# Four-layer graph network with adjacency aggregation, attention and layer normalisation

A Trainium2 kernel in raw Bass, and a series of changes to it. Each change is traced through the code, then its result is given.

The kernel keeps all 22 row tiles of `x` in `xrow` and runs four layers over them, streaming the adjacency rows through the two slots of `arow`. In each layer the tensor engine projects the turned rows by a weight, the scalar engine writes the high fp16 half of the result to `v16` and the vector engine writes the low half. The second phase turns adjacency or probability groups, splits them the same way into `pT`, multiplies them with `v16`, and updates and normalises each row tile. Layers 0 and 3 aggregate the adjacency itself, and layers 1 and 2 form attention probabilities in `arow`. Semaphores order every hand-over between engines, and `end_phase` joins four engines with a drain and a count on `phase_done`.

## The inputs

The reference program's inputs, by name, type and shape:

~~~text
x: float32 [2708, 512]
adj: float32 [2708, 2708]
L0_gnn_W: float32 [512, 512]
L0_gnn_b: float32 [512]
L1_gnn_W_Q: float32 [512, 512]
L1_gnn_W_K: float32 [512, 512]
L1_gnn_W_V: float32 [512, 512]
L2_gnn_Wq: float32 [512, 512]
L2_gnn_bq: float32 [512]
L2_gnn_Wk: float32 [512, 512]
L2_gnn_bk: float32 [512]
L2_gnn_Wv: float32 [512, 512]
L2_gnn_bv: float32 [512]
L3_gnn_W: float32 [512, 512]
L3_gnn_b: float32 [512]
~~~

## The kernel

This version passes the check below.

~~~python
from contextlib import ExitStack
import concourse.bass as bass
from concourse import mybir
F32 = mybir.dt.float32
F16 = mybir.dt.float16
BF16 = mybir.dt.bfloat16
I32 = mybir.dt.int32
ACT = mybir.ActivationFunctionType
ALU = mybir.AluOpType
AX = mybir.AxisListType
RMAX = bass.bass_isa.ReduceOp.max
P = 128
N = 2708
D = 512
KD = D // P
TILES = -(-N // P)
NP = TILES * P
TAIL = N - (TILES - 1) * P
CHUNKS = -(-N // 512)
RING = 4
HALF = 3
X_BITS, W_TOP, M_TOP, P_BITS = 10, 14, 13, 14
V_SHIFT = 2.0 ** -(9 + X_BITS)
EXP_MASK = 0x7F800000
LN_EPS = 1e-5
DEG_EPS = 1e-8
RSQRT_D = float(D) ** -0.5
FIRST, LAST = 2, TILES - 2
def width(c):
    return min(512, N - 512 * c)
def blocks(g):
    return range(4 * g, min(4 * g + 4, TILES))
def at_least(engine, semaphore, value):
    if not isinstance(value, int) or value > 0:
        engine.wait_ge(semaphore, value)
def over_tiles(engine, body, first=0, end=TILES):
    for t in range(first, FIRST):
        body(t, t % 2)
    with engine.Fori(FIRST, LAST - 1, 2) as t:
        body(t, 0)
        body(t + 1, 1)
    for t in range(LAST, end):
        body(t, t % 2)
def graph_layers(nc, x, adj, w0, b0, wq1, wk1, wv1, wq2, bq2, wk2, bk2, wv2, bv2, w3, b3, out):
    split_dram = nc.dram_tensor("split_weights", [6, P, 2 * KD * D], F16, kind="Internal").ap()
    V0, V1, V2, V3, M1, M2 = range(6)
    LAYERS = range(4)
    is_attention = [False, True, True, False]
    ctx = ExitStack()
    with ctx:
        def sb(name, shape, dt=F32):
            return ctx.enter_context(nc.sbuf_tensor(name, shape, dt))
        def sem(name):
            return ctx.enter_context(nc.semaphore(name))
        xrow = sb("xrow", [P, TILES, D])
        xT = sb("xT", [P, 2, KD, NP], F16)
        v16 = sb("v16", [P, 2, TILES, D], F16)
        arow = sb("arow", [P, 2, NP])
        pT = sb("pT", [P, RING, 2, 512], F16)
        qT = sb("qT", [P, 2, 2, KD, P], F16)
        w16 = sb("w16", [P, 2, KD, D], F16)
        m16 = sb("m16", [P, 2, KD, D], F16)
        junk = sb("junk", [P, N], BF16)
        bias = sb("bias", [P, 3, D])
        ubk = sb("ubk", [P, D])
        y = sb("y", [P, D])
        upd = sb("upd", [P, D])
        x_stage = [y, upd]
        ident = sb("ident", [P, P])
        bcol = sb("bcol", [P, 2, KD])
        bk_wide = sb("bk_wide", [P, KD, P])
        ones = sb("ones", [P, P])
        mhalf = sb("mhalf", [P, TILES])
        amax = sb("amax", [P, 8])
        bound = sb("bound", [P, 8])
        scale = sb("scale", [P, 8])
        inv = sb("inv", [P, 8])
        amax0 = sb("amax0", [P, 3])
        bound0 = sb("bound0", [P, 3])
        scale0 = sb("scale0", [P, 3])
        inv0 = sb("inv0", [P, 3])
        vq = sb("vq", [P, KD + 1])
        deg = sb("deg", [P, TILES])
        rabs = sb("rabs", [P, TILES])
        dis = sb("dis", [P, TILES])
        count = sb("count", [P, TILES])
        invdeg = sb("invdeg", [P, TILES])
        kz = sb("kz", [P, TILES])
        kout = sb("kout", [P, TILES])
        kself = sb("kself", [P, TILES])
        tmp = sb("tmp", [P, TILES])
        const = sb("const", [P, 4])
        rowsum = sb("rowsum", [P, 2])
        negmax = sb("negmax", [P, 2])
        cmax = sb("cmax", [P, 2, CHUNKS])
        tiny = sb("tiny", [P, 8])
        st6 = sb("st6", [P, 6])
        mv = sb("mv", [P, 2])
        vareps = sb("vareps", [P, 1])
        rstd = sb("rstd", [P, 1])
        whole = [xT[:, :, :, :].rearrange("p h k n -> p (h k n)").bitcast(F32),
                 v16[:, :, :, :].rearrange("p h t n -> p (h t n)").bitcast(F32),
                 m16[:, :, :, :].rearrange("p h k n -> p (h k n)").bitcast(F32)]
        def slot(i):
            at = KD * D * (i % 5)
            return whole[i // 5][:, at:at + KD * D]
        def slot3(i):
            return slot(i).rearrange("p (k n) -> p k n", k=KD)
        WQ1, WK1, WQ1T, WK1T, WQ2, WK2, W0, W0T, WV1, WV2, W3 = range(11)
        M1_SLOT, M2_SLOT, WV2T = WQ1, WK1, WQ1T
        final = [W0T, WV1, WV2T, W3, M1_SLOT, M2_SLOT]
        bank = [ctx.enter_context(nc.psum_tensor(f"bank{i}", [P, 512], F32)) for i in range(8)]
        score_bank, turn_bank, out_bank, q_bank = bank[0:3], bank[3:5], bank[5:7], bank[7]
        w_in = [sem(f"w_in{i}") for i in range(11)]
        small_in = sem("small_in")
        x_in = sem("x_in")
        a0_in = [sem(f"a0_in{i}") for i in range(2)]
        pads_zero = sem("pads_zero")
        constants_set = sem("constants_set")
        ident_zero = sem("ident_zero")
        ident_set = sem("ident_set")
        job_done = sem("job_done")
        job_taken = sem("job_taken")
        bounds_set = sem("bounds_set")
        bounds_all = sem("bounds_all")
        dve_step = sem("dve_step")
        scales_set = sem("scales_set")
        split_hi = sem("split_hi")
        split_lo = sem("split_lo")
        split_stored = sem("split_stored")
        summed_abs = sem("summed_abs")
        summed = sem("summed")
        pow_wanted = sem("pow_wanted")
        pow_done = sem("pow_done")
        phase_done = sem("phase_done")
        out_stored = sem("out_stored")
        w16_in = [None] + [sem(f"L{l}_w16_in") for l in (1, 2, 3)]
        m16_in = [None] + [sem(f"L{l}_m16_in") for l in (1, 2)]
        class Layer:
            def __init__(self, l):
                def named(what):
                    return sem(f"L{l}_{what}")
                self.x_staged = named("x_staged")
                self.x_turned = named("x_turned")
                self.xT_hi = named("xT_hi")
                self.xT_lo = named("xT_lo")
                self.v_ready = named("v_ready")
                self.v_hi = named("v_hi")
                self.v_lo = named("v_lo")
                self.a_in = [[named(f"a_in{s}{h}") for h in range(2)] for s in range(2)]
                self.group_turned = named("group_turned")
                self.group_hi = named("group_hi")
                self.group_lo = named("group_lo")
                self.group_used = named("group_used")
                self.out_taken = named("out_taken")
                self.norm_step = named("norm_step")
                self.var_ready = named("var_ready")
                self.rstd_ready = named("rstd_ready")
                self.row_done = named("row_done")
                if is_attention[l]:
                    self.q_ready = named("q_ready")
                    self.q_hi = named("q_hi")
                    self.q_lo = named("q_lo")
                    self.q_step = named("q_step")
                    self.scores_ready = named("scores_ready")
                    self.scores_taken = named("scores_taken")
                    self.max_step = named("max_step")
                    self.rowmax_ready = named("rowmax_ready")
                    self.probs_ready = named("probs_ready")
                if l == 0:
                    self.counted = named("counted")
        L = [Layer(l) for l in LAYERS]
        block = ctx.enter_context(nc.Block())
        def end_phase(engine, phase):
            engine.drain().then_inc(phase_done, 1)
            engine.wait_ge(phase_done, 4 * phase)
        def cols3(ap):
            return ap.rearrange("p (k n) -> p k n", k=KD)
        @block.sync
        def _(sp):
            for i, w in ((WQ1, wq1), (WK1, wk1), (WQ2, wq2), (WK2, wk2), (WV2, wv2), (W0, w0), (WV1, wv1), (W3, w3)):
                sp.dma_start(slot3(i), w.rearrange("(k p) n -> p k n", p=P)).then_inc(w_in[i], 16)
            sp.dma_start(bcol[:, 0, :], bq2.rearrange("(k p) -> p k", p=P), allow_slow_non_contiguous=True).then_inc(small_in, 16)
            sp.dma_start(bcol[:, 1, :], bk2.rearrange("(k p) -> p k", p=P), allow_slow_non_contiguous=True).then_inc(small_in, 16)
            for i, b in enumerate((b0, bv2, b3)):
                sp.dma_start(bias[:, i, :], b.partition_broadcast(P)).then_inc(small_in, 16)
            sp.wait_ge(pads_zero, 3)
            sp.dma_start(xrow[:, 0:TILES - 1, :],
                         x[0:N - TAIL, :].rearrange("(t p) n -> p t n", p=P)).then_inc(x_in, 16)
            sp.dma_start(xrow[0:TAIL, TILES - 1, :], x[N - TAIL:N, :]).then_inc(x_in, 16)
            for t in range(2):
                sp.dma_start(arow[:, t, 0:N], adj[t * P:(t + 1) * P, :]).then_inc(a0_in[t], 16)
            def first_row(t):
                return t * P if isinstance(t, int) else sp.snap(t * P)
            def first_pass(t, s):
                row0 = first_row(t)
                at_least(sp, summed_abs, t - 1)
                at_least(sp, summed, t - 1)
                if isinstance(t, int) and t == TILES - 1:
                    sp.dma_start(arow[0:TAIL, s, 0:N], adj[N - TAIL:N, :]).then_inc(a0_in[s], 16)
                else:
                    sp.dma_start(arow[:, s, 0:N], adj[bass.ds(row0, P), :]).then_inc(a0_in[s], 16)
            for n, which in enumerate((M1, M2, V1, V2, V3)):
                sp.wait_ge(split_lo, n + 1)
                sp.dma_start(split_dram[which], w16[:, :, :, :].rearrange("p h k n -> p (h k n)"))\
                    .then_inc(split_stored, 16)
            over_tiles(sp, first_pass, first=FIRST)
            for l in LAYERS:
                def load(t, s, l=l):
                    me = L[l]
                    rows = TAIL if isinstance(t, int) and t == TILES - 1 else P
                    row0 = first_row(t)
                    for h, (c0, c1) in enumerate(((0, 512 * HALF), (512 * HALF, N))):
                        if isinstance(t, int) and t < 2:
                            if l == 0:
                                sp.wait_ge(summed_abs, TILES - 1 + t)
                                sp.wait_ge(summed, TILES - 1 + t)
                            else:
                                sp.wait_ge(L[l - 1].group_turned, CHUNKS * (TILES - 2 + t) + (HALF, CHUNKS)[h])
                            if l == 1:
                                sp.wait_ge(L[0].counted, TILES - 1 + t)
                        else:
                            if l == 0:
                                sp.wait_ge(me.group_lo, (t - 1) * CHUNKS)
                            else:
                                sp.wait_ge(me.group_turned, (t - 2) * CHUNKS + (HALF, CHUNKS)[h])
                        sp.dma_start(arow[0:rows, s, c0:c1], adj[bass.ds(row0, rows), c0:c1])\
                            .then_inc(me.a_in[s][h], 16)
                def store(t):
                    rows = TAIL if isinstance(t, int) and t == TILES - 1 else P
                    row0 = first_row(t)
                    sp.wait_ge(L[3].row_done, t + 1)
                    if isinstance(t, int):
                        sp.dma_start(out[t * P:t * P + rows, :], xrow[0:rows, t, :]).then_inc(out_stored, 16)
                    else:
                        sp.dma_start(out[bass.ds(row0, P), :],
                                     xrow[:, bass.ds(t, 1), :].rearrange("p a n -> p (a n)"))\
                            .then_inc(out_stored, 16)
                load(0, 0)
                load(1, 1)
                if l < 3:
                    sp.wait_ge(phase_done, 4 * (2 + 2 * l))
                    sp.dma_start(w16[:, :, :, :].rearrange("p h k n -> p (h k n)"), split_dram[V0 + l + 1])\
                        .then_inc(w16_in[l + 1], 16)
                    over_tiles(sp, load, first=FIRST)
                    if is_attention[l + 1]:
                        sp.wait_ge(phase_done, 4 * (3 + 2 * l))
                        sp.dma_start(m16[:, :, :, :].rearrange("p h k n -> p (h k n)"), split_dram[M1 + l])\
                            .then_inc(m16_in[l + 1], 16)
                else:
                    for t in range(2, 4):
                        load(t, t % 2)
                    with sp.Fori(4, LAST - 1, 2) as t:
                        for j in range(2):
                            load(t + j, j)
                            store(t + (j - 4))
                    for t in range(LAST, TILES):
                        load(t, t % 2)
                    for t in range(LAST - 4, TILES):
                        store(t)
            sp.wait_ge(out_stored, 16 * TILES)
        @block.gpsimd
        def _(pool):
            nc.gpsimd.memset(ident[:, :], 0.0).then_inc(ident_zero, 1)
            pool.wait_ge(ident_zero, 1)
            nc.gpsimd.affine_select(out=ident[:, :], in_=ident[:, :], compare_op=ALU.not_equal, fill=1.0,
                                    base=0, pattern=[[-1, P]], channel_multiplier=1).then_inc(ident_set, 1)
            nc.gpsimd.memset(mhalf[:, :], -0.5).then_inc(constants_set, 1)
            nc.gpsimd.memset(ones[:, :], 1.0).then_inc(constants_set, 1)
            pool.wait_ge(bounds_set, 1)
            nc.gpsimd.partition_all_reduce(bound[:, 0:7], amax[:, 0:7], P, RMAX).then_inc(bounds_all, 1)
            pool.wait_ge(constants_set, 1)
            pool.wait_ge(pow_wanted, 1)
            nc.gpsimd.tensor_tensor(dis[:, :], tmp[:, :], mhalf[:, :], ALU.pow).then_inc(pow_done, 1)
            pool.wait_ge(bounds_set, 2)
            nc.gpsimd.partition_all_reduce(bound0[:, :], amax0[:, :], P, RMAX).then_inc(bounds_all, 1)
            end_phase(pool, 1)
            for l in LAYERS:
                def stage(t, s):
                    at_least(pool, L[l].x_turned, t - 1)
                    nc.gpsimd.tensor_copy(x_stage[s][:, :], xrow[:, bass.ds(t, 1), :].rearrange("p a n -> p (a n)"))\
                        .then_inc(L[l].x_staged, 1)
                over_tiles(pool, stage)
                end_phase(pool, 2 + 2 * l)
                with pool.Fori(0, TILES) as t:
                    pool.wait_ge(L[l].var_ready, t + 1)
                    nc.gpsimd.tensor_tensor(rstd[:, :], vareps[:, :], mhalf[:, 0:1], ALU.pow)\
                        .then_inc(L[l].rstd_ready, 1)
                end_phase(pool, 3 + 2 * l)
        @block.tensor
        def _(pe):
            job = [0]
            def begin_job():
                at_least(pe, job_taken, job[0] - 7)
                b = bank[job[0] % 8]
                job[0] += 1
                return b
            def turn_weights(i):
                pe.wait_ge(w_in[i], 16)
                for o in range(KD):
                    b = begin_job()
                    for k in range(KD):
                        last = nc.tensor.transpose(b[:, k * P:(k + 1) * P], slot3(i)[:, k, o * P:(o + 1) * P], ident[:, :])
                    last.then_inc(job_done, 1)
            def product(left, right):
                for i in range(KD):
                    b = begin_job()
                    for k in range(KD):
                        last = nc.tensor.matmul(b[:, :], slot3(left)[:, k, i * P:(i + 1) * P], slot3(right)[:, k, :],
                                                start=(k == 0), stop=(k == KD - 1))
                    last.then_inc(job_done, 1)
            pe.wait_ge(ident_set, 1)
            turn_weights(WQ1)
            turn_weights(WK1)
            pe.wait_ge(job_taken, 8)
            product(WQ1T, WK1T)
            pe.wait_ge(w_in[WQ2], 16)
            pe.wait_ge(w_in[WK2], 16)
            product(WQ2, WK2)
            pe.wait_ge(small_in, 16 * 5)
            pe.wait_ge(dve_step, 1)
            b = begin_job()
            for k in range(KD):
                last = nc.tensor.matmul(b[:, :], bk_wide[:, k, :], slot3(WQ2)[:, k, :], start=(k == 0), stop=(k == KD - 1))
            last.then_inc(job_done, 1)
            b = begin_job()
            for j in range(KD + 1):
                for k in range(KD):
                    left = slot3(WK2)[:, k, j * P:(j + 1) * P] if j < KD else bk_wide[:, k, :]
                    last = nc.tensor.matmul(b[:, j:j + 1], left, bcol[:, 0, k:k + 1], start=(k == 0), stop=(k == KD - 1))
            last.then_inc(job_done, 1)
            turn_weights(WV2)
            turn_weights(W0)
            end_phase(pe, 1)
            for l in LAYERS:
                me = L[l]
                def turn_x(t, s):
                    at_least(pe, me.xT_lo, t - 1)
                    pe.wait_ge(me.x_staged, t + 1)
                    for k in range(KD):
                        last = nc.tensor.transpose(turn_bank[s][:, k * P:(k + 1) * P],
                                                   x_stage[s][:, k * P:(k + 1) * P], ident[:, :])
                    last.then_inc(me.x_turned, 1)
                def project(t, s):
                    if not (isinstance(t, int) and t == TILES - 1):
                        turn_x(t + 1, 1 - s)
                    pe.wait_ge(me.xT_lo, t + 1)
                    at_least(pe, me.v_lo, t - 1)
                    n = 0
                    for xh, wh in ((0, 0), (0, 1), (1, 0)):
                        for k in range(KD):
                            last = nc.tensor.matmul(out_bank[s][:, :], xT[:, xh, k, bass.ds(t * P, P)],
                                                    w16[:, wh, k, :], start=(n == 0), stop=(n == 3 * KD - 1))
                            n += 1
                    last.then_inc(me.v_ready, 1)
                def turn_group(t, s, g):
                    G = t * CHUNKS + g
                    at_least(pe, me.group_lo, G - 1)
                    if is_attention[l]:
                        if g == 0:
                            pe.wait_ge(me.probs_ready, t + 1)
                    elif g in (0, HALF):
                        pe.wait_ge(me.a_in[s][g // HALF], (t - s) * 8 + 16)
                    b = turn_bank[g % 2]
                    for n, k in enumerate(blocks(g)):
                        last = nc.tensor.transpose(b[:, n * P:(n + 1) * P], arow[:, s, k * P:(k + 1) * P], ident[:, :])
                    last.then_inc(me.group_turned, 1)
                def use_group(t, s, g):
                    G = t * CHUNKS + g
                    r = (2 * s + g) % RING
                    if g == 0:
                        at_least(pe, me.out_taken, t - 1)
                    pe.wait_ge(me.group_lo, G + 1)
                    for n, k in enumerate(blocks(g)):
                        for ph, vh in ((0, 0), (0, 1), (1, 0)):
                            last = nc.tensor.matmul(out_bank[s][:, :], pT[:, r, ph, n * P:(n + 1) * P], v16[:, vh, k, :],
                                                    start=(k == 0 and ph + vh == 0), stop=(k == TILES - 1 and ph == 1))
                    last.then_inc(me.group_used, 1)
                def query(t, s):
                    at_least(pe, me.q_lo, t)
                    for j in range(KD):
                        n = 0
                        for mh, xh in ((0, 0), (0, 1), (1, 0)):
                            for k in range(KD):
                                last = nc.tensor.matmul(q_bank[:, j * P:(j + 1) * P], m16[:, mh, k, j * P:(j + 1) * P],
                                                        xT[:, xh, k, bass.ds(t * P, P)], start=(n == 0), stop=(n == 3 * KD - 1))
                                n += 1
                    last.then_inc(me.q_ready, 1)
                def scores(t, s, c):
                    if c == 0:
                        pe.wait_ge(me.q_lo, t + 1)
                    at_least(pe, me.scores_taken, t * CHUNKS + c - 2)
                    n, w = 0, width(c)
                    for qh, xh in ((0, 0), (0, 1), (1, 0)):
                        for k in range(KD):
                            last = nc.tensor.matmul(score_bank[c % 3][:, 0:w], qT[:, s, qh, k, :],
                                                    xT[:, xh, k, 512 * c:512 * c + w], start=(n == 0), stop=(n == 3 * KD - 1))
                            n += 1
                    last.then_inc(me.scores_ready, 1)
                def rows(t, s):
                    last_tile = isinstance(t, int) and t == TILES - 1
                    if is_attention[l]:
                        for c in range(CHUNKS):
                            if not last_tile:
                                if c == CHUNKS - 1:
                                    turn_group(t, s, 0)
                                scores(t + 1, 1 - s, c)
                                if c == 2 and not (isinstance(t, int) and t >= LAST):
                                    query(t + 2, s)
                        if last_tile:
                            turn_group(t, s, 0)
                    for g in range(CHUNKS):
                        if g + 1 < CHUNKS:
                            turn_group(t, s, g + 1)
                        elif not is_attention[l] and not last_tile:
                            turn_group(t + 1, 1 - s, 0)
                        use_group(t, s, g)
                if l:
                    pe.wait_ge(w16_in[l], 16)
                turn_x(0, 0)
                over_tiles(pe, project)
                end_phase(pe, 2 + 2 * l)
                if is_attention[l]:
                    pe.wait_ge(m16_in[l], 16)
                    query(0, 0)
                    query(1, 1)
                    for c in range(CHUNKS):
                        scores(0, 0, c)
                else:
                    turn_group(0, 0, 0)
                over_tiles(pe, rows)
                end_phase(pe, 3 + 2 * l)
        @block.scalar
        def _(act):
            job = [0]
            def take_job(dst, factor=1.0):
                act.wait_ge(job_done, job[0] + 1)
                b = bank[job[0] % 8]
                job[0] += 1
                nc.scalar.activation(dst, b[:, 0:dst.shape[-1]], ACT.Copy, scale=factor).then_inc(job_taken, 1)
            for i in (WQ1T, WK1T):
                for o in range(KD):
                    take_job(slot3(i)[:, o, :])
            for i in (M1_SLOT, M2_SLOT):
                for o in range(KD):
                    take_job(slot3(i)[:, o, :], RSQRT_D)
            take_job(ubk[:, :], RSQRT_D)
            take_job(vq[:, :], RSQRT_D)
            for i in (WV2T, W0T):
                for o in range(KD):
                    take_job(slot3(i)[:, o, :])
            act.wait_ge(scales_set, 1)
            for n, which in enumerate((M1, M2, V1, V2, V3, V0)):
                if n:
                    act.wait_ge(split_stored, 16 * n)
                if which in (V1, V3):
                    act.wait_ge(w_in[final[which]], 16)
                nc.scalar.activation(w16[:, 0, :, :].rearrange("p k n -> p (k n)"), slot(final[which]), ACT.Copy,
                                     scale=scale[:, which:which + 1]).then_inc(split_hi, 1)
            def sum_abs(t, s):
                act.wait_ge(a0_in[s], (t - s) * 8 + 16)
                at_least(act, summed_abs, t)
                nc.scalar.activation(junk[:, :], arow[:, s, 0:N], ACT.Abs,
                                     accum_out=rabs[:, t:t + 1] if isinstance(t, int) else rabs[:, bass.ds(t, 1)])\
                    .then_inc(summed_abs, 1)
            over_tiles(act, sum_abs)
            end_phase(act, 1)
            for l in LAYERS:
                me = L[l]
                x_factor = scale0[:, 2:3] if l == 0 else 2.0 ** X_BITS
                def project(t, s):
                    act.wait_ge(me.x_turned, t + 1)
                    nc.scalar.activation(xT[:, 0, :, bass.ds(t * P, P)], cols3(turn_bank[s][:, :]), ACT.Copy,
                                         scale=x_factor).then_inc(me.xT_hi, 1)
                    act.wait_ge(me.v_ready, t + 1)
                    factor = kz[:, bass.ds(t, 1)] if l == 0 else V_SHIFT
                    nc.scalar.activation(v16[:, 0, bass.ds(t, 1), :].rearrange("p a n -> p (a n)"), out_bank[s][:, :],
                                         ACT.Copy, scale=factor).then_inc(me.v_hi, 1)
                def group_hi(t, s, g):
                    G = t * CHUNKS + g
                    r = (2 * s + g) % RING
                    act.wait_ge(me.group_turned, G + 1)
                    at_least(act, me.group_used, G - RING + 1)
                    w = P * len(blocks(g))
                    nc.scalar.activation(pT[:, r, 0, 0:w], turn_bank[g % 2][:, 0:w], ACT.Copy,
                                         scale=2.0 ** P_BITS if is_attention[l] else scale0[:, 1:2])\
                        .then_inc(me.group_hi, 1)
                def query_hi(t, s):
                    act.wait_ge(me.q_ready, t + 1)
                    at_least(act, me.scores_ready, (t - 1) * CHUNKS)
                    for j in range(KD):
                        if l == 2:
                            last = nc.scalar.activation(qT[:, s, 0, j, :], q_bank[:, j * P:(j + 1) * P], ACT.Identity,
                                                        scale=V_SHIFT, bias=vq[:, j:j + 1])
                        elif j == 0:
                            last = nc.scalar.activation(qT[:, s, 0, :, :], cols3(q_bank[:, :]), ACT.Copy, scale=V_SHIFT)
                    last.then_inc(me.q_hi, 1)
                def exps(t, s):
                    act.wait_ge(me.rowmax_ready, t + 1)
                    at_least(act, me.out_taken, t - 1)
                    nc.scalar.activation(arow[:, s, 0:N], arow[:, s, 0:N], ACT.Exp, bias=negmax[:, s:s + 1],
                                         scale=const[:, 0:1], accum_out=rowsum[:, s:s + 1]).then_inc(me.probs_ready, 1)
                def rows(t, s):
                    last_tile = isinstance(t, int) and t == TILES - 1
                    if is_attention[l] and not (isinstance(t, int) and t >= LAST):
                        query_hi(t + 2, s)
                    for g in range(CHUNKS):
                        group_hi(t, s, g)
                    if is_attention[l] and not last_tile:
                        exps(t + 1, 1 - s)
                over_tiles(act, project)
                end_phase(act, 2 + 2 * l)
                if is_attention[l]:
                    query_hi(0, 0)
                    query_hi(1, 1)
                    exps(0, 0)
                over_tiles(act, rows)
                end_phase(act, 3 + 2 * l)
        @block.vector
        def _(dve):
            steps = [0]
            def step(ins):
                ins.then_inc(dve_step, 1)
                steps[0] += 1
                dve.wait_ge(dve_step, steps[0])
            def powers(bound_, scale_, inv_, tops):
                w = len(tops)
                step(nc.vector.tensor_scalar(inv_[:, 0:w], bound_[:, 0:w], 2.0 ** -100, 2.0 ** 100, ALU.max, ALU.min))
                step(nc.vector.tensor_scalar(inv_[:, 0:w].bitcast(I32), inv_[:, 0:w].bitcast(I32), EXP_MASK, None,
                                             ALU.bitwise_and))
                step(nc.vector.reciprocal(scale_[:, 0:w], inv_[:, 0:w]))
                for i, top in enumerate(tops):
                    if top:
                        nc.vector.tensor_scalar(scale_[:, i:i + 1], scale_[:, i:i + 1], 2.0 ** top, None, ALU.mult)
                        step(nc.vector.tensor_scalar(inv_[:, i:i + 1], inv_[:, i:i + 1], 2.0 ** -top, None, ALU.mult))
            dve.wait_ge(small_in, 16 * 5)
            dve.wait_ge(constants_set, 2)
            for k in range(KD):
                last = nc.vector.tensor_scalar(bk_wide[:, k, :], ones[:, :], bcol[:, 1, k:k + 1], None, ALU.mult)
            step(last)
            nc.vector.memset(xrow[:, TILES - 1, :], 0.0).then_inc(pads_zero, 1)
            for s in range(2):
                nc.vector.memset(arow[:, s, N:NP], 0.0).then_inc(pads_zero, 1)
            for i, w in ((V0, W0), (V1, WV1), (V2, WV2), (V3, W3)):
                dve.wait_ge(w_in[w], 16)
                nc.vector.tensor_reduce(amax[:, i:i + 1], slot(w), AX.X, ALU.max, apply_absolute_value=True)
            for i, n in ((M1, 12), (M2, 16)):
                dve.wait_ge(job_taken, n)
                nc.vector.tensor_reduce(amax[:, i:i + 1], slot(final[i]), AX.X, ALU.max, apply_absolute_value=True)
            dve.wait_ge(job_taken, 18)
            step(nc.vector.tensor_reduce(amax[:, 6:7], vq[:, 0:KD], AX.X, ALU.max, apply_absolute_value=True))
            nc.vector.tensor_scalar(amax[:, 6:7], amax[:, 6:7], 2.0 ** -9, None, ALU.mult).then_inc(bounds_set, 1)
            dve.wait_ge(bounds_all, 1)
            step(nc.vector.tensor_tensor(bound[:, M2:M2 + 1], bound[:, M2:M2 + 1], bound[:, 6:7], ALU.max))
            powers(bound, scale, inv, [W_TOP] * 4 + [M_TOP] * 2)
            nc.vector.tensor_scalar(vq[:, 0:KD], vq[:, 0:KD], scale[:, M2:M2 + 1], 2.0 ** -9, ALU.mult, ALU.mult)\
                .then_inc(scales_set, 1)
            dve.wait_ge(job_taken, 26)
            for n, which in enumerate((M1, M2, V1, V2, V3, V0)):
                dve.wait_ge(split_hi, n + 1)
                nc.vector.scalar_tensor_tensor(w16[:, 1, :, :].rearrange("p k n -> p (k n)"), slot(final[which]),
                                               scale[:, which:which + 1],
                                               w16[:, 0, :, :].rearrange("p k n -> p (k n)"),
                                               ALU.mult, ALU.subtract).then_inc(split_lo, 1)
            dve.wait_ge(x_in, 32)
            nc.vector.tensor_reduce(amax0[:, 2:3], xrow[:, :, :].rearrange("p t n -> p (t n)"), AX.X, ALU.max,
                                    apply_absolute_value=True)
            def sum_row(t, s):
                dve.wait_ge(a0_in[s], (t - s) * 8 + 16)
                nc.vector.tensor_reduce(deg[:, t:t + 1] if isinstance(t, int) else deg[:, bass.ds(t, 1)],
                                        arow[:, s, 0:N], AX.X, ALU.add).then_inc(summed, 1)
            over_tiles(dve, sum_row)
            dve.wait_ge(summed, TILES)
            nc.vector.tensor_scalar(tmp[:, :], deg[:, :], DEG_EPS, None, ALU.add).then_inc(pow_wanted, 1)
            dve.wait_ge(summed_abs, TILES)
            step(nc.vector.tensor_reduce(amax0[:, 1:2], rabs[:, :], AX.X, ALU.max))
            dve.wait_ge(pow_done, 1)
            nc.vector.tensor_reduce(amax0[:, 0:1], dis[:, :], AX.X, ALU.max).then_inc(bounds_set, 1)
            dve.wait_ge(bounds_all, 2)
            powers(bound0, scale0, inv0, [0, W_TOP, W_TOP])
            step(nc.vector.tensor_scalar(kz[:, :], dis[:, :], scale0[:, 0:1], 2.0 ** -25, ALU.mult, ALU.mult))
            step(nc.vector.tensor_scalar(kout[:, :], dis[:, :], inv0[:, 0:1], inv0[:, 1:2], ALU.mult, ALU.mult))
            step(nc.vector.tensor_scalar(kout[:, :], kout[:, :], inv0[:, 2:3], inv[:, V0:V0 + 1], ALU.mult, ALU.mult))
            step(nc.vector.tensor_scalar(kout[:, :], kout[:, :], 2.0 ** 25, None, ALU.mult))
            end_phase(dve, 1)
            for l in LAYERS:
                me = L[l]
                x_factor = scale0[:, 2:3] if l == 0 else 2.0 ** X_BITS
                def row(buf, t):
                    return buf[:, t, :] if isinstance(t, int) else buf[:, bass.ds(t, 1), :].rearrange("p a n -> p (a n)")
                if is_attention[l]:
                    step(nc.vector.tensor_scalar(const[:, 0:1], inv[:, M1 + l - 1:M1 + l], 0.5, None, ALU.mult))
                    step(nc.vector.tensor_scalar(const[:, 1:2], scale[:, M1 + l - 1:M1 + l], 4.0, None, ALU.mult))
                    step(nc.vector.tensor_scalar(const[:, 2:3], inv[:, V0 + l:V0 + l + 1], 2.0 ** (9 - P_BITS), None, ALU.mult))
                if l == 3:
                    step(nc.vector.tensor_scalar(tmp[:, :], count[:, :], 1.0, None, ALU.max))
                    step(nc.vector.reciprocal(invdeg[:, :], tmp[:, :]))
                    step(nc.vector.tensor_scalar(const[:, 0:1], inv[:, V3:V3 + 1], 2.0 ** 9, None, ALU.mult))
                    step(nc.vector.tensor_scalar(kout[:, :], invdeg[:, :], inv0[:, 1:2], const[:, 0:1], ALU.mult, ALU.mult))
                    step(nc.vector.tensor_scalar(kself[:, :], invdeg[:, :], 1.0, const[:, 0:1], ALU.add, ALU.mult))
                def project(t, s):
                    dve.wait_ge(me.xT_hi, t + 1)
                    nc.vector.scalar_tensor_tensor(xT[:, 1, :, bass.ds(t * P, P)], cols3(turn_bank[s][:, :]), x_factor,
                                                   xT[:, 0, :, bass.ds(t * P, P)], ALU.mult, ALU.subtract)\
                        .then_inc(me.xT_lo, 1)
                    dve.wait_ge(me.v_hi, t + 1)
                    factor = kz[:, bass.ds(t, 1)] if l == 0 else V_SHIFT
                    nc.vector.scalar_tensor_tensor(row(v16[:, 1], t), out_bank[s][:, :], factor, row(v16[:, 0], t),
                                                   ALU.mult, ALU.subtract).then_inc(me.v_lo, 1)
                def group_lo(t, s, g):
                    G = t * CHUNKS + g
                    r = (2 * s + g) % RING
                    dve.wait_ge(me.group_hi, G + 1)
                    w = P * len(blocks(g))
                    nc.vector.scalar_tensor_tensor(pT[:, r, 1, 0:w], turn_bank[g % 2][:, 0:w],
                                                   2.0 ** P_BITS if is_attention[l] else scale0[:, 1:2],
                                                   pT[:, r, 0, 0:w], ALU.mult, ALU.subtract).then_inc(me.group_lo, 1)
                def query_lo(t, s):
                    dve.wait_ge(me.q_hi, t + 1)
                    if l == 2:
                        for j in range(KD):
                            last = nc.vector.tensor_scalar(upd[:, j * P:(j + 1) * P], q_bank[:, j * P:(j + 1) * P], V_SHIFT,
                                                           vq[:, j:j + 1], ALU.mult, ALU.add)
                        last.then_inc(me.q_step, 1)
                        dve.wait_ge(me.q_step, t + 1)
                        nc.vector.tensor_tensor(qT[:, s, 1, :, :], cols3(upd[:, :]), qT[:, s, 0, :, :],
                                                ALU.subtract).then_inc(me.q_lo, 1)
                    else:
                        nc.vector.scalar_tensor_tensor(qT[:, s, 1, :, :], cols3(q_bank[:, :]), V_SHIFT, qT[:, s, 0, :, :],
                                                       ALU.mult, ALU.subtract).then_inc(me.q_lo, 1)
                TILE_STEPS = CHUNKS + (4 if l == 2 else 1)
                def scores_taken(t, s, c):
                    if c in (0, HALF):
                        dve.wait_ge(me.a_in[s][c // HALF], (t - s) * 8 + 16)
                    dve.wait_ge(me.scores_ready, t * CHUNKS + c + 1)
                    a = arow[:, s, 512 * c:512 * c + width(c)]
                    b = score_bank[c % 3][:, 0:width(c)]
                    if l == 1:
                        nc.vector.tensor_tensor(a, b, a, ALU.mult).then_inc(me.scores_taken, 1)
                    else:
                        nc.vector.scalar_tensor_tensor(a, a, const[:, 1:2], b, ALU.mult, ALU.add)\
                            .then_inc(me.scores_taken, 1)
                def chunk_max(t, s, c):
                    dve.wait_ge(me.scores_taken, t * CHUNKS + c + 1)
                    nc.vector.tensor_reduce(cmax[:, s, c:c + 1], arow[:, s, 512 * c:512 * c + width(c)], AX.X, ALU.max)\
                        .then_inc(me.max_step, 1)
                def row_max(t, s):
                    n = t * TILE_STEPS + CHUNKS
                    dve.wait_ge(me.max_step, n)
                    top = tiny[:, 1:2]
                    nc.vector.tensor_reduce(top, cmax[:, s, :], AX.X, ALU.max).then_inc(me.max_step, 1)
                    dve.wait_ge(me.max_step, n + 1)
                    if l == 1:
                        nc.vector.tensor_scalar(negmax[:, s:s + 1], top, const[:, 0:1], -1.0, ALU.mult, ALU.mult)\
                            .then_inc(me.rowmax_ready, 1)
                        return
                    r, r_all, logit_max = tiny[:, 2:3], tiny[:, 3:4], tiny[:, 4:5]
                    nc.vector.scalar_tensor_tensor(junk[:, 0:D], row(xrow, t), 1.0, ubk[:, :], ALU.mult, ALU.mult,
                                                   accum_out=r).then_inc(me.max_step, 1)
                    dve.wait_ge(me.max_step, n + 2)
                    nc.vector.tensor_tensor(r_all, r, vq[:, KD:KD + 1], ALU.add).then_inc(me.max_step, 1)
                    dve.wait_ge(me.max_step, n + 3)
                    nc.vector.tensor_scalar(logit_max, top, const[:, 0:1], r_all, ALU.mult, ALU.add)\
                        .then_inc(me.max_step, 1)
                    dve.wait_ge(me.max_step, n + 4)
                    nc.vector.tensor_tensor(negmax[:, s:s + 1], r_all, logit_max, ALU.subtract)\
                        .then_inc(me.rowmax_ready, 1)
                NORM_STEPS = (2, 3, 4, 4)[l]
                def update(t, s):
                    n = [t * NORM_STEPS]
                    def norm_step(ins):
                        ins.then_inc(me.norm_step, 1)
                        n[0] = n[0] + 1
                        dve.wait_ge(me.norm_step, n[0])
                    acc = out_bank[s][:, :]
                    dve.wait_ge(me.group_used, (t + 1) * CHUNKS)
                    if is_attention[l]:
                        dve.wait_ge(me.probs_ready, t + 1)
                        norm_step(nc.vector.reciprocal(tiny[:, 5:6], rowsum[:, s:s + 1]))
                        norm_step(nc.vector.tensor_tensor(tiny[:, 6:7], tiny[:, 5:6], const[:, 2:3], ALU.mult))
                        nc.vector.scalar_tensor_tensor(y[:, :], acc, tiny[:, 6:7], row(xrow, t), ALU.mult, ALU.add)\
                            .then_inc(me.out_taken, 1)
                        dve.wait_ge(me.out_taken, t + 1)
                        if l == 2:
                            norm_step(nc.vector.tensor_tensor(y[:, :], y[:, :], bias[:, 1, :], ALU.add))
                    elif l == 0:
                        nc.vector.scalar_tensor_tensor(y[:, :], acc, kout[:, bass.ds(t, 1)], row(xrow, t), ALU.mult, ALU.add)\
                            .then_inc(me.out_taken, 1)
                        dve.wait_ge(me.out_taken, t + 1)
                        norm_step(nc.vector.tensor_tensor(y[:, :], y[:, :], bias[:, 0, :], ALU.add))
                    else:
                        norm_step(nc.vector.tensor_tensor(upd[:, :], row(v16[:, 0], t), row(v16[:, 1], t), ALU.add))
                        norm_step(nc.vector.scalar_tensor_tensor(upd[:, :], upd[:, :], kself[:, bass.ds(t, 1)], bias[:, 2, :],
                                                                 ALU.mult, ALU.add))
                        nc.vector.scalar_tensor_tensor(upd[:, :], acc, kout[:, bass.ds(t, 1)], upd[:, :], ALU.mult, ALU.add)\
                            .then_inc(me.out_taken, 1)
                        dve.wait_ge(me.out_taken, t + 1)
                        norm_step(nc.vector.scalar_tensor_tensor(y[:, :], upd[:, :], 0.0, row(xrow, t), ALU.max, ALU.add))
                    nc.vector.bn_stats(st6[:, :], y[:, :])
                    dve.drain()
                    norm_step(nc.vector.bn_aggr(mv[:, :], st6[:, :]))
                    nc.vector.tensor_scalar(vareps[:, :], mv[:, 1:2], LN_EPS, None, ALU.add).then_inc(me.var_ready, 1)
                def normalise(t):
                    dve.wait_ge(me.rstd_ready, t + 1)
                    nc.vector.tensor_scalar(row(xrow, t), y[:, :], mv[:, 0:1], rstd[:, 0:1], ALU.subtract, ALU.mult)\
                        .then_inc(me.row_done, 1)
                def rows(t, s):
                    first = isinstance(t, int) and t == 0
                    last_tile = isinstance(t, int) and t == TILES - 1
                    if is_attention[l]:
                        for c in range(CHUNKS):
                            if not last_tile:
                                scores_taken(t + 1, 1 - s, c)
                                if c == 2 and not (isinstance(t, int) and t >= LAST):
                                    query_lo(t + 2, s)
                                if c:
                                    chunk_max(t + 1, 1 - s, c - 1)
                            if c == 0 and not first:
                                update(t - 1, 1 - s)
                            if c == 3 and not first:
                                normalise(t - 1)
                            if c == 4:
                                group_lo(t, s, 0)
                        if not last_tile:
                            chunk_max(t + 1, 1 - s, CHUNKS - 1)
                            row_max(t + 1, 1 - s)
                        for g in range(1, CHUNKS):
                            group_lo(t, s, g)
                        return
                    for g in range(CHUNKS):
                        group_lo(t, s, g)
                        if g == 1 and not first:
                            update(t - 1, 1 - s)
                        if g == 3 and not first:
                            normalise(t - 1)
                        if l == 0 and g == 4:
                            for h in range(2):
                                dve.wait_ge(me.a_in[s][h], (t - s) * 8 + 16)
                            nc.vector.tensor_scalar(junk[:, :], arow[:, s, 0:N], 0.0, None, ALU.not_equal, ALU.add,
                                                    accum_out=count[:, bass.ds(t, 1)]).then_inc(me.counted, 1)
                over_tiles(dve, project)
                end_phase(dve, 2 + 2 * l)
                if is_attention[l]:
                    query_lo(0, 0)
                    query_lo(1, 1)
                    for c in range(CHUNKS):
                        scores_taken(0, 0, c)
                        chunk_max(0, 0, c)
                    row_max(0, 0)
                over_tiles(dve, rows)
                update(TILES - 1, (TILES - 1) % 2)
                normalise(TILES - 1)
                end_phase(dve, 3 + 2 * l)
_INS = ["x", "adj", "L0_gnn_W", "L0_gnn_b", "L1_gnn_W_Q", "L1_gnn_W_K", "L1_gnn_W_V", "L2_gnn_Wq", "L2_gnn_bq",
        "L2_gnn_Wk", "L2_gnn_bk", "L2_gnn_Wv", "L2_gnn_bv", "L3_gnn_W", "L3_gnn_b"]
def kernel(**inputs):
    import numpy as _np
    import concourse.bacc as _bacc
    from concourse import mybir as _mybir
    from concourse.bass_utils import run_bass_kernel_spmd as _run
    nc = _bacc.Bacc("TRN2", target_bir_lowering=False, num_devices=1)
    arrays, args = {}, []
    for name in _INS:
        a = _np.ascontiguousarray(inputs[name])
        arrays[f"in_{name}"] = a
        args.append(nc.dram_tensor(f"in_{name}", a.shape, _mybir.dt.from_np(a.dtype), kind="ExternalInput").ap())
    args.append(nc.dram_tensor("out_x", (N, D), F32, kind="ExternalOutput").ap())
    graph_layers(nc, *args)
    r = _run(nc, [arrays], core_ids=[0])
    return r.results[0]["out_x"]
~~~

## The check

Each version is built for the chip and then run in the instruction-level simulator with its race detector on. The run must end, and the outputs must be finite and agree with the reference within bounds. A version can fail by a data race (a PSUM bank conflict among them), a semaphore race, a deadlock, NaN or inf, wrong values, a read of memory that it has not written, or a refusal by the build. The simulator fills memory that was never written with NaN and refuses most reads of bytes that still belong to an earlier tile.

## Change 1, to the kernel above

~~~diff
--- before.py
+++ after.py
@@ -84,7 +84,7 @@
         rabs = sb("rabs", [P, TILES])
         dis = sb("dis", [P, TILES])
         count = sb("count", [P, TILES])
-        invdeg = sb("invdeg", [P, TILES])
+        dinv = sb("dinv", [P, TILES])
         kz = sb("kz", [P, TILES])
         kout = sb("kout", [P, TILES])
         kself = sb("kself", [P, TILES])
@@ -125,6 +125,7 @@
         bounds_all = sem("bounds_all")
         dve_step = sem("dve_step")
         scales_set = sem("scales_set")
+        factors_set = sem("factors_set")
         split_hi = sem("split_hi")
         split_lo = sem("split_lo")
         split_stored = sem("split_stored")
@@ -210,6 +211,7 @@
                     me = L[l]
                     rows = TAIL if isinstance(t, int) and t == TILES - 1 else P
                     row0 = first_row(t)
+                    counted = t - 1 if isinstance(t, int) else sp.snap(t - 1)
                     for h, (c0, c1) in enumerate(((0, 512 * HALF), (512 * HALF, N))):
                         if isinstance(t, int) and t < 2:
                             if l == 0:
@@ -220,10 +222,9 @@
                             if l == 1:
                                 sp.wait_ge(L[0].counted, TILES - 1 + t)
                         else:
+                            sp.wait_ge(me.group_turned, (t - 2) * CHUNKS + (HALF, CHUNKS)[h])
                             if l == 0:
-                                sp.wait_ge(me.group_lo, (t - 1) * CHUNKS)
-                            else:
-                                sp.wait_ge(me.group_turned, (t - 2) * CHUNKS + (HALF, CHUNKS)[h])
+                                sp.wait_ge(me.counted, counted)
                         sp.dma_start(arow[0:rows, s, c0:c1], adj[bass.ds(row0, rows), c0:c1])\
                             .then_inc(me.a_in[s][h], 16)
                 def store(t):
@@ -276,6 +277,9 @@
             nc.gpsimd.partition_all_reduce(bound0[:, :], amax0[:, :], P, RMAX).then_inc(bounds_all, 1)
             end_phase(pool, 1)
             for l in LAYERS:
+                if l == 3:
+                    pool.wait_ge(pow_wanted, 2)
+                    nc.gpsimd.tensor_tensor(dinv[:, :], tmp[:, :], mhalf[:, :], ALU.pow).then_inc(pow_done, 1)
                 def stage(t, s):
                     at_least(pool, L[l].x_turned, t - 1)
                     nc.gpsimd.tensor_copy(x_stage[s][:, :], xrow[:, bass.ds(t, 1), :].rearrange("p a n -> p (a n)"))\
@@ -473,7 +477,7 @@
                     nc.scalar.activation(xT[:, 0, :, bass.ds(t * P, P)], cols3(turn_bank[s][:, :]), ACT.Copy,
                                          scale=x_factor).then_inc(me.xT_hi, 1)
                     act.wait_ge(me.v_ready, t + 1)
-                    factor = kz[:, bass.ds(t, 1)] if l == 0 else V_SHIFT
+                    factor = V_SHIFT if is_attention[l] else kz[:, bass.ds(t, 1)]
                     nc.scalar.activation(v16[:, 0, bass.ds(t, 1), :].rearrange("p a n -> p (a n)"), out_bank[s][:, :],
                                          ACT.Copy, scale=factor).then_inc(me.v_hi, 1)
                 def group_hi(t, s, g):
@@ -508,6 +512,8 @@
                         group_hi(t, s, g)
                     if is_attention[l] and not last_tile:
                         exps(t + 1, 1 - s)
+                if l == 3:
+                    act.wait_ge(factors_set, 1)
                 over_tiles(act, project)
                 end_phase(act, 2 + 2 * l)
                 if is_attention[l]:
@@ -593,18 +599,23 @@
                     step(nc.vector.tensor_scalar(const[:, 1:2], scale[:, M1 + l - 1:M1 + l], 4.0, None, ALU.mult))
                     step(nc.vector.tensor_scalar(const[:, 2:3], inv[:, V0 + l:V0 + l + 1], 2.0 ** (9 - P_BITS), None, ALU.mult))
                 if l == 3:
-                    step(nc.vector.tensor_scalar(tmp[:, :], count[:, :], 1.0, None, ALU.max))
-                    step(nc.vector.reciprocal(invdeg[:, :], tmp[:, :]))
+                    nc.vector.tensor_scalar(tmp[:, :], count[:, :], 1.0, None, ALU.max).then_inc(pow_wanted, 1)
+                    dve.wait_ge(pow_done, 2)
+                    step(nc.vector.tensor_scalar(kz[:, :], dinv[:, :], V_SHIFT, None, ALU.mult))
                     step(nc.vector.tensor_scalar(const[:, 0:1], inv[:, V3:V3 + 1], 2.0 ** 9, None, ALU.mult))
-                    step(nc.vector.tensor_scalar(kout[:, :], invdeg[:, :], inv0[:, 1:2], const[:, 0:1], ALU.mult, ALU.mult))
-                    step(nc.vector.tensor_scalar(kself[:, :], invdeg[:, :], 1.0, const[:, 0:1], ALU.add, ALU.mult))
+                    step(nc.vector.tensor_scalar(kout[:, :], dinv[:, :], inv0[:, 1:2], const[:, 0:1], ALU.mult, ALU.mult))
+                    step(nc.vector.reciprocal(kself[:, :], dinv[:, :]))
+                    step(nc.vector.tensor_tensor(kself[:, :], kself[:, :], dinv[:, :], ALU.add))
+                    nc.vector.tensor_scalar(kself[:, :], kself[:, :], const[:, 0:1], None, ALU.mult)\
+                        .then_inc(factors_set, 1)
+                    dve.wait_ge(factors_set, 1)
                 def project(t, s):
                     dve.wait_ge(me.xT_hi, t + 1)
                     nc.vector.scalar_tensor_tensor(xT[:, 1, :, bass.ds(t * P, P)], cols3(turn_bank[s][:, :]), x_factor,
                                                    xT[:, 0, :, bass.ds(t * P, P)], ALU.mult, ALU.subtract)\
                         .then_inc(me.xT_lo, 1)
                     dve.wait_ge(me.v_hi, t + 1)
-                    factor = kz[:, bass.ds(t, 1)] if l == 0 else V_SHIFT
+                    factor = V_SHIFT if is_attention[l] else kz[:, bass.ds(t, 1)]
                     nc.vector.scalar_tensor_tensor(row(v16[:, 1], t), out_bank[s][:, :], factor, row(v16[:, 0], t),
                                                    ALU.mult, ALU.subtract).then_inc(me.v_lo, 1)
                 def group_lo(t, s, g):
~~~

The change gives layer 3 a `count ** -0.5` factor, split over `kz` in both `project` functions, `kout` and `kself`, and makes layer 0's reloads wait on `group_turned` and `counted`. Two things are to be checked: whether the layer 3 output scaled through `kz`, `kout` and `kself` matches the reference, and whether `group_turned` and the snapped `counted` value cover every reader of the reloaded `arow` slot.

`count` holds the nonzeros of each adjacency row and `tmp` takes that number as at least 1, called c here, so the Pool `ALU.pow` gives `dinv` = c^-0.5, and both `project` functions scale by `kz` = c^-0.5 · `V_SHIFT`. Row j of `v16` thus carries c_j^-0.5 · z_j. `kself` is (c_i^0.5 + c_i^-0.5) · `const`; on row i the product is (1 + 1/c_i) · z_i, the self term that `invdeg` + 1 gave.

The neighbour term is another matter. `use_group` sums a_ij · c_j^-0.5 · z_j, and `kout` multiplies by c_i^-0.5, so the weight is a_ij / sqrt(c_i · c_j). The kernel above puts no factor on j and uses `invdeg`: a_ij / c_i. With c_i = 4 and c_j = 1 the weight is 1/2 where 1/4 belongs. The two agree only if every neighbour has row i's count.

In layer 0 a slot is read by the transposes of `turn_group` and by the vector engine's count. The load of tile t waits for `group_turned` at (t - 2) · 6 + 3 or + 6 and `counted` at t - 1, which cover tile t - 2. The reload is ordered; the layer 3 aggregate is wrong.

Verdict: it gives wrong values.

Result: the version gave wrong values.

~~~text
output 0 (2708, 512): relative error 5.874e-02 (under 2e-2 is asked for); farthest at (0, 425): -0.2916208803653717 for -1.1737643480300903
~~~

## Change 2, to the kernel above

~~~diff
--- before.py
+++ after.py
@@ -84,7 +84,7 @@
         rabs = sb("rabs", [P, TILES])
         dis = sb("dis", [P, TILES])
         count = sb("count", [P, TILES])
-        invdeg = sb("invdeg", [P, TILES])
+        dinv = sb("dinv", [P, TILES])
         kz = sb("kz", [P, TILES])
         kout = sb("kout", [P, TILES])
         kself = sb("kself", [P, TILES])
@@ -125,6 +125,7 @@
         bounds_all = sem("bounds_all")
         dve_step = sem("dve_step")
         scales_set = sem("scales_set")
+        factors_set = sem("factors_set")
         split_hi = sem("split_hi")
         split_lo = sem("split_lo")
         split_stored = sem("split_stored")
@@ -220,10 +221,9 @@
                             if l == 1:
                                 sp.wait_ge(L[0].counted, TILES - 1 + t)
                         else:
+                            sp.wait_ge(me.group_turned, (t - 2) * CHUNKS + (HALF, CHUNKS)[h])
                             if l == 0:
-                                sp.wait_ge(me.group_lo, (t - 1) * CHUNKS)
-                            else:
-                                sp.wait_ge(me.group_turned, (t - 2) * CHUNKS + (HALF, CHUNKS)[h])
+                                sp.wait_ge(me.counted, t - 1)
                         sp.dma_start(arow[0:rows, s, c0:c1], adj[bass.ds(row0, rows), c0:c1])\
                             .then_inc(me.a_in[s][h], 16)
                 def store(t):
@@ -276,6 +276,9 @@
             nc.gpsimd.partition_all_reduce(bound0[:, :], amax0[:, :], P, RMAX).then_inc(bounds_all, 1)
             end_phase(pool, 1)
             for l in LAYERS:
+                if l == 3:
+                    pool.wait_ge(pow_wanted, 2)
+                    nc.gpsimd.tensor_tensor(dinv[:, :], tmp[:, :], mhalf[:, :], ALU.pow).then_inc(pow_done, 1)
                 def stage(t, s):
                     at_least(pool, L[l].x_turned, t - 1)
                     nc.gpsimd.tensor_copy(x_stage[s][:, :], xrow[:, bass.ds(t, 1), :].rearrange("p a n -> p (a n)"))\
@@ -508,6 +511,8 @@
                         group_hi(t, s, g)
                     if is_attention[l] and not last_tile:
                         exps(t + 1, 1 - s)
+                if l == 3:
+                    act.wait_ge(factors_set, 1)
                 over_tiles(act, project)
                 end_phase(act, 2 + 2 * l)
                 if is_attention[l]:
@@ -593,18 +598,23 @@
                     step(nc.vector.tensor_scalar(const[:, 1:2], scale[:, M1 + l - 1:M1 + l], 4.0, None, ALU.mult))
                     step(nc.vector.tensor_scalar(const[:, 2:3], inv[:, V0 + l:V0 + l + 1], 2.0 ** (9 - P_BITS), None, ALU.mult))
                 if l == 3:
-                    step(nc.vector.tensor_scalar(tmp[:, :], count[:, :], 1.0, None, ALU.max))
-                    step(nc.vector.reciprocal(invdeg[:, :], tmp[:, :]))
+                    nc.vector.tensor_scalar(tmp[:, :], count[:, :], 1.0, None, ALU.max).then_inc(pow_wanted, 1)
+                    dve.wait_ge(pow_done, 2)
+                    step(nc.vector.tensor_scalar(kz[:, :], dinv[:, :], V_SHIFT, None, ALU.mult))
                     step(nc.vector.tensor_scalar(const[:, 0:1], inv[:, V3:V3 + 1], 2.0 ** 9, None, ALU.mult))
-                    step(nc.vector.tensor_scalar(kout[:, :], invdeg[:, :], inv0[:, 1:2], const[:, 0:1], ALU.mult, ALU.mult))
-                    step(nc.vector.tensor_scalar(kself[:, :], invdeg[:, :], 1.0, const[:, 0:1], ALU.add, ALU.mult))
+                    step(nc.vector.tensor_scalar(kout[:, :], dinv[:, :], inv0[:, 1:2], const[:, 0:1], ALU.mult, ALU.mult))
+                    step(nc.vector.reciprocal(kself[:, :], dinv[:, :]))
+                    step(nc.vector.tensor_tensor(kself[:, :], kself[:, :], dinv[:, :], ALU.add))
+                    nc.vector.tensor_scalar(kself[:, :], kself[:, :], const[:, 0:1], None, ALU.mult)\
+                        .then_inc(factors_set, 1)
+                    dve.wait_ge(factors_set, 1)
                 def project(t, s):
                     dve.wait_ge(me.xT_hi, t + 1)
                     nc.vector.scalar_tensor_tensor(xT[:, 1, :, bass.ds(t * P, P)], cols3(turn_bank[s][:, :]), x_factor,
                                                    xT[:, 0, :, bass.ds(t * P, P)], ALU.mult, ALU.subtract)\
                         .then_inc(me.xT_lo, 1)
                     dve.wait_ge(me.v_hi, t + 1)
-                    factor = kz[:, bass.ds(t, 1)] if l == 0 else V_SHIFT
+                    factor = V_SHIFT if is_attention[l] else kz[:, bass.ds(t, 1)]
                     nc.vector.scalar_tensor_tensor(row(v16[:, 1], t), out_bank[s][:, :], factor, row(v16[:, 0], t),
                                                    ALU.mult, ALU.subtract).then_inc(me.v_lo, 1)
                 def group_lo(t, s, g):
~~~

The change builds layer 3's `kz`, `kout` and `kself` from `dinv`, uses `kz` in the vector engine's `project`, and makes layer 0's reloads wait on `group_turned` and `counted`. Two things are to be checked: whether the layer 3 halves of `v16` from both engines form an accurate split of one value, and whether the `counted` wait at `t - 1` protects `arow` until its last read.

The scalar engine keeps `factor = kz[:, bass.ds(t, 1)] if l == 0 else V_SHIFT`, so in layer 3 the high half is fp16(b · `V_SHIFT`). The vector engine waits on `v_hi` and writes fp16(b · `kz` - high), with `kz` = c^-0.5 · `V_SHIFT`. For c = 4 the low half is about -0.5 of the high one instead of a small remainder. The halves add to b · `kz`, but only to about 2^-11 of the high half: a coarse split, though a minor fault here.

What decides is the value they add to: row j carries c_j^-0.5 · z_j. `kself` = (c^0.5 + c^-0.5) · `const` undoes this for the self term. `use_group` sums over j before `kout` applies c_i^-0.5, giving weight a_ij / sqrt(c_i · c_j), where the kernel above has a_ij / c_i through `invdeg`. A neighbour with c_j = 1 of a row with c_i = 4 counts double.

`counted` reaches t - 1 when tile t - 2 has been counted, and `group_turned` covers its transposes, so `arow` is safe. The layer 3 neighbour sums are wrong.

Verdict: it gives wrong values.

Result: the version gave wrong values.

~~~text
output 0 (2708, 512): relative error 5.874e-02 (under 2e-2 is asked for); farthest at (0, 425): -0.291781485080719 for -1.1737643480300903
~~~

## Change 3, to the kernel above

~~~diff
--- before.py
+++ after.py
@@ -199,7 +199,7 @@
                 if isinstance(t, int) and t == TILES - 1:
                     sp.dma_start(arow[0:TAIL, s, 0:N], adj[N - TAIL:N, :]).then_inc(a0_in[s], 16)
                 else:
-                    sp.dma_start(arow[:, s, 0:N], adj[bass.ds(row0, P), :]).then_inc(a0_in[s], 16)
+                    sp.dma_start(arow[:, s, 0:N], adj[bass.ds(t * P, P), :]).then_inc(a0_in[s], 16)
             for n, which in enumerate((M1, M2, V1, V2, V3)):
                 sp.wait_ge(split_lo, n + 1)
                 sp.dma_start(split_dram[which], w16[:, :, :, :].rearrange("p h k n -> p (h k n)"))\
@@ -209,7 +209,6 @@
                 def load(t, s, l=l):
                     me = L[l]
                     rows = TAIL if isinstance(t, int) and t == TILES - 1 else P
-                    row0 = first_row(t)
                     for h, (c0, c1) in enumerate(((0, 512 * HALF), (512 * HALF, N))):
                         if isinstance(t, int) and t < 2:
                             if l == 0:
@@ -220,11 +219,10 @@
                             if l == 1:
                                 sp.wait_ge(L[0].counted, TILES - 1 + t)
                         else:
+                            sp.wait_ge(me.group_turned, (t - 2) * CHUNKS + (HALF, CHUNKS)[h])
                             if l == 0:
-                                sp.wait_ge(me.group_lo, (t - 1) * CHUNKS)
-                            else:
-                                sp.wait_ge(me.group_turned, (t - 2) * CHUNKS + (HALF, CHUNKS)[h])
-                        sp.dma_start(arow[0:rows, s, c0:c1], adj[bass.ds(row0, rows), c0:c1])\
+                                sp.wait_ge(me.counted, t - 1)
+                        sp.dma_start(arow[0:rows, s, c0:c1], adj[bass.ds(t * P, rows), c0:c1])\
                             .then_inc(me.a_in[s][h], 16)
                 def store(t):
                     rows = TAIL if isinstance(t, int) and t == TILES - 1 else P
~~~

The change passes `t * P` directly to the `adj` slices in place of the snapped `row0`, and makes layer 0's reloads wait on `group_turned` and `counted` instead of `group_lo`. Two things are to be checked: whether `bass.ds(t * P, rows)` gives the right rows for each loop tile, and whether the two waits cover every layer 0 reader of the `arow` half being overwritten.

Inside `Fori`, `t * P` is an expression on the loop variable, the same form that `xT[:, xh, k, bass.ds(t * P, P)]` uses in the other engines' loops. Loop tiles run from 2 to 19, so slices start at 256 to 2432 and end by row 2559. Tile 20 is static, rows 2560 to 2687, and tile 21 takes `rows` = 20 from 2688, ending at 2707. `store` still makes its own `row0`. The row addresses are right.

In layer 0 a slot has two readers: the transposes of `turn_group`, and the count over `arow[:, s, 0:N]`. Groups 0 to 2 read columns 0 to 1535, groups 3 to 5 the rest. Half 0 waits for `group_turned` at (t - 2) · 6 + 3, half 1 at + 6; the Trainium skill's page "TensorE: Matmul & The Clock Gate" says matmuls complete in program order, so each increment covers its whole group. `counted` at t - 1 means tile t - 2's count has completed. That count needs only tiles already loaded, so no circle forms, and both readers are finished before the overwrite.

Verdict: it passes the check.

Result: the version passed the check.

## Change 4, to the kernel above

~~~diff
--- before.py
+++ after.py
@@ -473,7 +473,7 @@
                     nc.scalar.activation(xT[:, 0, :, bass.ds(t * P, P)], cols3(turn_bank[s][:, :]), ACT.Copy,
                                          scale=x_factor).then_inc(me.xT_hi, 1)
                     act.wait_ge(me.v_ready, t + 1)
-                    factor = kz[:, bass.ds(t, 1)] if l == 0 else V_SHIFT
+                    factor = V_SHIFT if is_attention[l] else kz[:, bass.ds(t, 1)]
                     nc.scalar.activation(v16[:, 0, bass.ds(t, 1), :].rearrange("p a n -> p (a n)"), out_bank[s][:, :],
                                          ACT.Copy, scale=factor).then_inc(me.v_hi, 1)
                 def group_hi(t, s, g):
~~~

The change makes the scalar engine's `project` scale the high half of `v16` by `kz` in layer 3 as well as layer 0. Two things are to be checked: whether the high and low halves of `v16` in layer 3 still carry the projected value to the needed precision, and whether `kz` holds a factor suited to layer 3 when it is read.

In layer 3 the scalar engine now writes high = fp16(b · `kz`), and the vector engine, after `v_hi`, writes low = fp16(b · `V_SHIFT` - high) from the stored high half. The rounding of high cancels, so the halves add to b · `V_SHIFT` within the rounding of low, at most 2^-11 of low. `use_group` omits the product of the low halves of `pT` and `v16`; the low half of `pT` is at most about 2^-11 of its value, so that costs another 2^-11. The total, near 2^-10, is one part in a thousand.

`kz` is written once, before `end_phase(dve, 1)`, and the scalar engine passes `phase_done` long before layer 3. It holds `dis` · `scale0[:, 0:1]` · 2^-25, where the scale is the reciprocal of the power of two at or below the largest `dis`. So `kz` is below 2^-24, 1/32 of `V_SHIFT` = 2^-19. High stays small, low carries at least 31/32 of the old value and stays inside the old fp16 range. `kout` and `kself` expect b · `V_SHIFT`, and that sum is unchanged.

Verdict: it passes the check.

Result: the version passed the check.

## Change 5, on top of change 4

~~~diff
--- before.py
+++ after.py
@@ -473,7 +473,7 @@
                     nc.scalar.activation(xT[:, 0, :, bass.ds(t * P, P)], cols3(turn_bank[s][:, :]), ACT.Copy,
                                          scale=x_factor).then_inc(me.xT_hi, 1)
                     act.wait_ge(me.v_ready, t + 1)
-                    factor = V_SHIFT if is_attention[l] else kz[:, bass.ds(t, 1)]
+                    factor = kz[:, bass.ds(t, 1)] if l == 0 else V_SHIFT
                     nc.scalar.activation(v16[:, 0, bass.ds(t, 1), :].rearrange("p a n -> p (a n)"), out_bank[s][:, :],
                                          ACT.Copy, scale=factor).then_inc(me.v_hi, 1)
                 def group_hi(t, s, g):
@@ -604,7 +604,7 @@
                                                    xT[:, 0, :, bass.ds(t * P, P)], ALU.mult, ALU.subtract)\
                         .then_inc(me.xT_lo, 1)
                     dve.wait_ge(me.v_hi, t + 1)
-                    factor = kz[:, bass.ds(t, 1)] if l == 0 else V_SHIFT
+                    factor = V_SHIFT if is_attention[l] else kz[:, bass.ds(t, 1)]
                     nc.vector.scalar_tensor_tensor(row(v16[:, 1], t), out_bank[s][:, :], factor, row(v16[:, 0], t),
                                                    ALU.mult, ALU.subtract).then_inc(me.v_lo, 1)
                 def group_lo(t, s, g):
@@ -665,7 +665,7 @@
                     dve.wait_ge(me.max_step, n + 4)
                     nc.vector.tensor_tensor(negmax[:, s:s + 1], r_all, logit_max, ALU.subtract)\
                         .then_inc(me.rowmax_ready, 1)
-                NORM_STEPS = (2, 3, 4, 4)[l]
+                NORM_STEPS = (3, 4, 5, 5)[l]
                 def update(t, s):
                     n = [t * NORM_STEPS]
                     def norm_step(ins):
@@ -696,8 +696,7 @@
                             .then_inc(me.out_taken, 1)
                         dve.wait_ge(me.out_taken, t + 1)
                         norm_step(nc.vector.scalar_tensor_tensor(y[:, :], upd[:, :], 0.0, row(xrow, t), ALU.max, ALU.add))
-                    nc.vector.bn_stats(st6[:, :], y[:, :])
-                    dve.drain()
+                    norm_step(nc.vector.bn_stats(st6[:, :], y[:, :]))
                     norm_step(nc.vector.bn_aggr(mv[:, :], st6[:, :]))
                     nc.vector.tensor_scalar(vareps[:, :], mv[:, 1:2], LN_EPS, None, ALU.add).then_inc(me.var_ready, 1)
                 def normalise(t):
~~~

The change returns the scalar engine's `project` to `V_SHIFT` in layer 3, gives the vector engine's `project` `kz` there, and replaces the drain after `bn_stats` with a `norm_step`. Two things are to be checked: whether `NORM_STEPS` equals the number of `norm_step` calls per tile in every layer, and whether the two halves of `v16` sum to the value layer 3's `kout` and `kself` expect.

Each `update` now issues `norm_step` for `bn_stats` and `bn_aggr`. Layer 0 adds one for the bias: 3. Layer 1 adds the reciprocal and its product: 4. Layer 2 adds the bias to those: 5. Layer 3 adds the sum, the `kself` step and the `ALU.max` step: 5. `(3, 4, 5, 5)` matches, and each wait holds until its own increment, so `st6` is complete before `bn_aggr` reads it.

In layer 3 the scalar engine writes high = fp16(b · `V_SHIFT`), and the vector engine writes low = fp16(b · `kz` - high). Their sum is b · `kz`. `kz` still holds phase 1's `dis` · `scale0[:, 0:1]` · 2^-25, and the scaled `dis` is below 2, so `kz` < 2^-24 while `V_SHIFT` is 2^-19. The sum is less than 1/32 of b · `V_SHIFT`, with a factor set by each source row's `dis`.

`kout` and `kself` carry `const[:, 0:1]` = `inv` · 2^9, which together with the 2^10 that `X_BITS` puts on x undoes `V_SHIFT`, and nothing of `kz`. Every summand of layer 3's neighbour and self terms shrinks by more than 32 before the `ALU.max` step, leaving little beyond bias and residual, so the normalised rows are wrong.

Verdict: it gives wrong values.

Result: the version gave wrong values.

~~~text
output 0 (2708, 512): relative error 6.838e-01 (under 2e-2 is asked for); farthest at (1865, 139): -2.430797815322876 for 4.456908702850342
~~~
